# A change to a kernel

A Trainium2 kernel in raw Bass. Each change is traced through the code before it is run; then its result is given, and at the end why.

## The inputs

The reference program's inputs, by name, type and shape:

~~~text
L0_attn_x: float32 [2, 1024, 128]
L0_attn_norm_w: float32 [128]
L0_attn_Wq: float32 [128, 128]
L0_attn_Wk: float32 [128, 128]
L0_attn_Wv: float32 [128, 128]
L0_attn_Wqf: float32 [8, 16]
L0_attn_Wkf: float32 [8, 16]
L0_attn_Wout: float32 [256, 128]
L0_ffn_Wgate: float32 [128, 8]
L0_ffn_bgate: float32 [8]
L0_ffn_W1: float32 [8, 128, 256]
L0_ffn_b1: float32 [8, 256]
L0_ffn_W2: float32 [8, 128, 256]
L0_ffn_b2: float32 [8, 256]
L0_ffn_Wg: float32 [8, 256, 256]
L0_ffn_bg: float32 [8, 256]
L0_ffn_Wl: float32 [8, 256, 256]
L0_ffn_bl: float32 [8, 256]
L0_ffn_W3: float32 [8, 256, 128]
L0_ffn_b3: float32 [8, 128]
~~~

## The kernel

This version passes the check below. Parts that the changes do not touch are left out, as marked.

~~~python
from contextlib import ExitStack
import numpy as np
import concourse.bass as bass
from concourse import mybir
ALU = mybir.AluOpType
ACT = mybir.ActivationFunctionType
AX = mybir.AxisListType
F32 = mybir.dt.float32
BF16 = mybir.dt.bfloat16
B, T, D = 2, 1024, 128
H, HD = 16, 8
WINDOW = 64
CH = 128
NC = B * T // CH
GC = 4
NG = NC // GC
GT = GC * CH
UNITS = 4
UD = HD + 1
NF = UD * (UD + 1) // 2
FS = 48
SLOTW = 288
PR = 2 * FS
# ... lines 24 to 30 left out
E, F = 8, 256
TOPK = 2
N = B * T
REGION = N + CH
ROW = D + 2 * E
NT = TOPK * N // CH + E - 1
MORE = NT - E
# ... lines 38 to 87 left out
def build(nc, ins, con, out):
    with ExitStack() as ctx:
        sb = lambda n, s, d=F32: ctx.enter_context(nc.sbuf_tensor(n, s, d))
        sem = lambda n: ctx.enter_context(nc.semaphore(n))
# ... lines 92 to 96 left out
        ident = sb("ident", [128, 128])
# ... lines 98 to 120 left out
        hT = sb("hT", [D, WINDOW + N])
        kv_tok = sb("kv_tok", [CH, NC, 3, D])
        rest = sb("rest", [D, 3, GT])
        w12_ = sb("w12", [D, E * 2 * F])
        wgl_ = sb("wgl", [128, E * 2 * 2 * F])
# ... lines 126 to 133 left out
        phik = sb("phik", [CH, 2, H, FS])
        v1 = sb("v1", [CH, 2, 2, 2, SLOTW])
# ... lines 136 to 153 left out
        bgate = sb("bgate", [128, E])
        iota8 = sb("iota8", [128, E])
        tokid = sb("tokid", [CH, NC])
        before = sb("before", [128, 128], BF16)
# ... lines 158 to 178 left out
        table = sb("table", [1, 2, MORE], mybir.dt.int32)
        counts_i = sb("counts_i", [1, E], mybir.dt.int32)
        ntile_i = sb("ntile_i", [1, E], mybir.dt.int32)
        ntile = sb("ntile", [1, E])
        ends = sb("ends", [1, E])
        tmpt = sb("tmpt", [1, 4, MORE])
        cmp8 = sb("cmp8", [1, 2, MORE, E])
# ... lines 186 to 206 stand in the diff
        res = [ks_[:].rearrange("p a w h t -> p (a w h t)").bitcast(F32)[:, 2048 * k:2048 * (k + 1)].rearrange("p (c d) -> p c d", c=NC) for k in range(2)]
        ps = ctx.enter_context(nc.psum_tensor("ps", [128, 8, 512], F32))
        SQ, ST, A, OUT0, OUT1, PHI, KV, TR = range(8)
        i_in, n_in, w_in, f_in, c_in, r_in, s_in = (sem(n) for n in ("i_in", "n_in", "w_in", "f_in", "c_in", "r_in", "s_in"))
        x_in = [sem(f"x_in{g}") for g in range(NG)]
        zeroed = sem("zeroed")
        wstep, wstep_c = sem("wstep"), sem("wstep_c")
        mv_ready, ve_ready, pow_ready, rb_ready, h_ready = (sem(n) for n in ("mv_ready", "ve_ready", "pow_ready", "rb_ready", "h_ready"))
        hps_ready, hT_ready = sem("hps_ready"), sem("hT_ready")
        proj_ready, part0, rest1, part1, part2 = (sem(n) for n in ("proj_ready", "part0", "rest1", "part1", "part2"))
        kv_proj, kv_even, kv_odd = sem("kv_proj"), sem("kv_even"), sem("kv_odd")
        parts_out = [sem(f"parts_out{g}") for g in range(NG)]
        keys0_in, keys1_in, win_in, lin_in = ([sem(f"{n}{p}") for p in range(2)] for n in ("keys0_in", "keys1_in", "win_in", "lin_in"))
        sq_ready, max_done, nh_done, mneg_ready = sem("sq_ready"), sem("max_done"), sem("nh_done"), sem("mneg_ready")
        a_ready, square_done, amask_ready = sem("a_ready"), sem("square_done"), sem("amask_ready")
        phi_ready, phisq_done, inter_done = sem("phi_ready"), sem("phisq_done"), sem("inter_done")
        us, ut_done, v1_ready, phik_ready, cross_ready, kv_ready, state_done, state_zeroed = (sem(n) for n in ("us", "ut_done", "v1_ready", "phik_ready", "cross_ready", "kv_ready", "state_done", "state_zeroed"))
        st_ready, exp_done, out_ready, evac_done = sem("st_ready"), sem("exp_done"), sem("out_ready"), sem("evac_done")
        t_out, t_cat, cat_copied, wout_ready = (sem(n) for n in ("t_out", "t_cat", "cat_copied", "wout_ready"))
        den_ready, rec_ready, att_ready = (sem(n) for n in ("den_ready", "rec_ready", "att_ready"))
        xaffine, xh_ready, x1_ready, st2_done, mv2_ready, ve2_ready, rstd2_ready, h2_ready = (
            sem(n) for n in ("xaffine", "xh_ready", "x1_ready", "st2_done", "mv2_ready", "ve2_ready", "rstd2_ready", "h2_ready"))
        done = sem("done")
        settled = sem("settled")
        xin_ready = [sem(f"xin_ready{k}") for k in range(4)]
        y_out = [sem(f"y_out{k}") for k in range(4)]
        (r_logit, r_top, r_idx, r_idxf, r_oh, r_member, r_gap, r_egap, r_ws, r_w, r_w2, r_tmp, r_row, r_place, r_placed, r_slotf, r_slot,
         r_count, pos_ready, staged, scattered) = tuple(sem(n) for n in (
# ... lines 235 to 248 stand in the diff
        def values16(tile, lo, hi):
# ... lines 250 to 262 stand in the diff
                    return t
                if t not in known:
                    if t == E:
                        engine.wait_ge(table_ready, 1)
# ... lines 267 to 280 stand in the diff
        def part_of(g, t, part):
            if t == 1:
                return kp[:, part, bass.ds(g * GT + WINDOW, GT)]
            return qa[:, t // 2, part, bass.ds(g * GT, GT)]
        def pad_regions(engine):
            engine.wait_ge(tail_ready, 1)
            for e in range(E):
                row = engine.value_load(tail_i[0:1, e:e + 1], min_val=0, max_val=E * REGION - CH)
                engine.dma_start(routed[bass.ds(row, CH), :], padrows[:]).then_inc(padded, 16)
        block = ctx.enter_context(nc.Block())
        @block.sync
        def _(sp):
# ... lines 293 to 303 left out
            def router_in():
# ... lines 305 to 307 left out
                sp.dma_start(wout[:, 0, :], ins["Wout"][0:D, :]).then_inc(r_in, 16)
                sp.dma_start(wout[:, 1, :], ins["Wout"][D:2 * D, :]).then_inc(r_in, 16)
                sp.dma_start(wgate[:], ins["Wgate"]).then_inc(r_in, 16)
                sp.dma_start(bgate[:], ins["bgate"].rearrange("(a e) -> a e", a=1).to_broadcast([128, E])).then_inc(r_in, 16)
            def write_parts(g):
                sp.wait_ge(part2, 3 * (g + 1))
                for p in range(3):
                    sp.dma_start(qa_parts[p, :, :, :, g * GT:(g + 1) * GT].rearrange("d a h t -> h d a t"),
                                 qa[:, :, p, g * GT:(g + 1) * GT]).then_inc(parts_out[g], 16)
                    lo = WINDOW + g * GT if g else 0
                    sp.dma_start(k_parts[2 - p, :, :, lo:WINDOW + (g + 1) * GT].rearrange("d h t -> h d t"),
                                 kp[:, p, lo:WINDOW + (g + 1) * GT]).then_inc(parts_out[g], 16)
# ... lines 320 to 323 left out
            def load_keys(c, p, w, landed):
                for s, qp, kpp, n in RUNS:
                    lo = c * CH + w * WINDOW
                    sp.dma_start(ks[HD * s:HD * (s + n), p, w],
                                 k_parts[kpp:kpp + n, :, :, lo:lo + CH].rearrange("s d h t -> (s d) h t")).then_inc(landed, 16)
# ... lines 329 to 351 left out
            sp.wait_ge(r_in, 16 * N_R)
            sp.dma_start(routed[0:E * REGION, :].rearrange("(e r) w -> r e w", e=E)[0:CH],
                         padrows[:].rearrange("p (a w) -> p a w", a=1).to_broadcast([CH, E, ROW])).then_inc(first_padded, 16)
            for g in range(1, NG):
                sp.wait_ge(parts_out[g], 16 * WRITES)
# ... lines 357 to 378 stand in the diff
                else:
                    row = sp.value_load(table[0:1, 1, j - E:j - E + 1], min_val=0, max_val=E * REGION)
                sp.dma_start(xin[:, k, :], routed[bass.ds(row, CH), :]).then_inc(xin_ready[k], 16)
            for j in range(4):
                load_tile(j, j)
            pad_regions(sp)
            for j in range(4, E):
                load_tile(j, j % 4)
            sp.wait_ge(table_ready, 1)
            sp.wait_ge(padded, 16 * (E + 1))
            for j in range(E, NT):
                load_tile(j, j % 4)
            for k in range(4):
                sp.wait_ge(y_out[k], 16 * ((NT - k + 3) // 4))
            for g in range(NG):
                for k in range(2):
                    lo = k * N + g * GT
                    sp.dma_start(res[k][:, g * GC:(g + 1) * GC], results[lo:lo + GT, :].rearrange("(c p) d -> p c d", p=CH)).then_inc(res_in[g], 16)
# ... lines 397 to 401 left out
        def _(pe):
            mm = nc.tensor.matmul
            def weights_folded():
                pe.wait_ge(f_in, 16 * N_F)
                mm(ps[:, KV, 0:D], wfeat[:, 0, :], wfeat[:, 1, :], start=True, stop=True).then_inc(wstep, 1)
                pe.wait_ge(wstep_c, 1)
                mm(ps[:, PHI, 0:D], wqT[:], mblk[:], start=True, stop=True).then_inc(wstep, 1)
# ... lines 409 to 415 left out
            def group(g, last):
                pe.wait_ge(hT_ready, g + 1)
                if not g:
                    pe.wait_ge(w_in, 16 * N_W)
                for t, w in enumerate((wq[:], wkv[:, 0, :], wa[:])):
# ... lines 421 to 425 left out
                    mm(ps[:, SQ + t, :], w, hT[:, bass.ds(g * GT + WINDOW, GT)], start=True, stop=True).then_inc(proj_ready, 1)
                if not last:
                    transposes(g + 1)
                for cc in range(GC):
                    bank, lo = OUT0 + cc % 2, g * GT + cc * CH
# ... lines 431 to 493 left out
            def window_scores(n, u, p, i):
# ... lines 495 to 499 left out
                j, hf = u // 2, u % 2
# ... lines 501 to 506 left out
            def linear_scores(n, u, p):
                if u == 0:
                    pe.wait_ge(lin_in[p], QUARTER * (n // (2 * UNITS) + 1))
                    pe.wait_ge(keys1_in[p], QUARTER * (n // (2 * UNITS) + 1))
                if not isinstance(n, int) or n:
                    pe.wait_ge(square_done, n)
                for g in range(4):
                    t = mm(ps[:, A, g * CH:(g + 1) * CH], ks[:, p, 1, 4 * u + g, :], as_[:, p, 4 * u + g, :], start=True, stop=True)
                t.then_inc(a_ready, 1)
                if u % 2 == 0:
                    if n:
                        pe.wait_ge(phisq_done, n // 2)
                    for r in range(2):
                        t = mm(ps[0:PR, PHI, :], sums[:, r, :], as_[:, p, 4 * (u + r):4 * (u + r) + 4, :], start=r == 0, stop=r == 1)
                    t.then_inc(phi_ready, 1)
            def chunk(c, p, i):
                later, kf = folded(c)
# ... lines 524 to 529 stand in the diff
                        window_scores(n + 1, 0, 1 - p, i + p)
                    if c and u:
                        post(c, u, p)
                    pe.wait_ge(mneg_ready, n + 1)
                    if n:
                        pe.wait_ge(exp_done, n)
                    for hh in range(8):
                        h = 8 * hf + hh
                        mm(ps[:, ST, hh * WINDOW:(hh + 1) * WINDOW], ks[:, p, j, h, :], qs[:, p, h, j * WINDOW:(j + 1) * WINDOW],
                           start=(hh == 0), stop=False, skip_group_check=True)
                    for pr in range(4):
                        for part in range(2):
                            t = mm(ps[:, ST, pr * CH:(pr + 1) * CH], mneg[:, u % 2, part, pr:pr + 1].to_broadcast([128, 128]), identb[:],
                                   start=False, stop=(part == 1), skip_group_check=True)
# ... lines 544 to 565 stand in the diff
                        if pair > 1:
                            pe.wait_ge(evac_done, pair - 1)
                        if c % (T // CH):
                            pe.wait_ge(state_done, 2 * folded(c - 1)[1] + j + 1)
                        elif c:
                            pe.wait_ge(state_zeroed, 1)
                        for g in range(4):
                            t = mm(ps[32 * g:32 * g + 32, bank, 0:CH], state[:, c % 2, j, 32 * g:32 * g + 32], phiq[:, pair % 2, g, :],
                                   start=True, stop=False, skip_group_check=True)
                        t.then_inc(inter_done, 1)
                    pe.wait_ge(amask_ready, n + 1)
# ... lines 577 to 582 stand in the diff
                        at = CH + hf * WINDOW
                        t = mm(ps[32 * g:32 * g + 32, bank, at:at + WINDOW], slot32(v1[:, p, j], 8 * hf + hh),
                               pmat[:, u % 2, hh, :], start=False, stop=True, skip_group_check=True)
                    t.then_inc(out_ready, 1)
            window_scores(0, 0, 0, 0)
            linear_scores(0, 0, 0)
            for c in range(NC):
                chunk(c, c % 2, c // 2)
            for c in range(NC, NC + 2):
                for u in range(UNITS):
# ... lines 593 to 645 stand in the diff
            act.dma_start(ident[:], con["ident"]).then_inc(i_in, 16)
            act.dma_start(norm_w[:], ins["norm_w"].rearrange("(d a) -> d a", a=1)).then_inc(n_in, 16)
            for dst, src in ((wq[:], ins["Wq"]), (wkv[:, 0, :], ins["Wk"]), (wkv[:, 1, :], ins["Wv"])):
                act.dma_start(dst, src).then_inc(w_in, 16)
            act.wait_ge(n_in, 16)
            def normed(g):
                act.wait_ge(hps_ready, g + 1)
                a_(hT[:, bass.ds(g * GT + WINDOW, GT)], ps[:, TR, :], ACT.Copy, scale=norm_w[:, 0:1]).then_inc(hT_ready, 1)
            def group(g, last):
                for t in range(3):
                    if not g and t == 2:
                        act.wait_ge(wstep, 2)
                        nc.scalar.mul(wa[:], ps[:, PHI, 0:D], 0.5).then_inc(wstep_c, 1)
                    act.wait_ge(proj_ready, 3 * g + t + 1)
                    a_(part_of(g, t, 0), ps[:, SQ + t, :], ACT.Copy, scale=float(HD) ** -0.5 if t == 0 else 1.0).then_inc(part0, 1)
                for t in range(3):
                    act.wait_ge(rest1, 3 * g + t + 1)
                    nc.scalar.copy(part_of(g, t, 1), rest[:, t, :]).then_inc(part1, 1)
                if not last:
                    normed(g + 1)
                for cc in range(0, GC, 2):
                    act.wait_ge(kv_proj, g * GC + cc + 1)
                    nc.scalar.copy(kv_tok[:, g * GC + cc].rearrange("p w d -> p (w d)"), ps[:, OUT0, 0:3 * D]).then_inc(kv_even, 1)
# ... lines 669 to 671 left out
            def gap_exp(r):
                act.wait_ge(r_gap, r + 1)
                a_(egap[:], gap[:], ACT.Exp).then_inc(r_egap, 1)
            def post(c, u):
# ... lines 676 to 678 left out
                if u == 0 and has[1]:
                    if c > 1:
                        act.wait_ge(x1_ready, c - 1)
                    a_(xh[:], x_all[:, c - 1, :], ACT.Identity, scale=xscale[:, c - 1:c], bias=xbias[:, c - 1:c]).then_inc(xh_ready, 1)
                if u == 1 and (has[1] or has[2]):
                    lo, hi = (0 if has[1] else 2), (3 if has[2] else 2)
                    act.wait_ge(t_cat, c)
                    nc.scalar.copy(catT[:, lo:hi].rearrange("p k t -> p (k t)"), ps[:, TR, lo * CH:hi * CH]).then_inc(cat_copied, 1)
                if u == 3 and has[2] and c >= NC:
                    gap_exp(c - 2)
            def squares(n, u):
# ... lines 690 to 692 left out
                a_(amat[:, u % 2].rearrange("p g t -> p (g t)"), ps[:, A, :], ACT.Square).then_inc(square_done, 1)
                if u % 2 == 0:
                    act.wait_ge(phi_ready, n // 2 + 1)
                    a_(phiq[:, n // 2 % 2].rearrange("p g t -> p (g t)"), ps[0:PR, PHI, :], ACT.Square).then_inc(phisq_done, 1)
            def chunk(c, p):
                for u in range(UNITS):
# ... lines 699 to 703 left out
                    a_(pmat[:, u % 2].rearrange("p g t -> p (g t)"), ps[:, ST, :], ACT.Exp).then_inc(exp_done, 1)
                    if c < NC - 1 or u < 3:
                        squares(n + 1, (u + 1) % 4)
                    if u % 2:
                        bank, a = OUT0 + pair % 2, u // 2
# ... lines 709 to 711 left out
                        nc.scalar.copy(linT[:, p, a, :], ps[:, bank, 0:CH])
                        nc.scalar.copy(winT[:, p, :, a * WINDOW:(a + 1) * WINDOW],
                                       ps[:, bank, CH:2 * CH].rearrange("p (k t) -> p k t", k=2)).then_inc(evac_done, 1)
            act.wait_ge(xaffine, 1)
            squares(0, 0)
            for c in range(NC):
                chunk(c, c % 2)
# ... lines 719 to 751 stand in the diff
            v = nc.vector
            v.memset(hT[:, 0:WINDOW], 0.0).then_inc(settled, 1)
            var = mv[:, :, 1]
            def statistics(g):
                at = slice(g * GC, (g + 1) * GC)
# ... lines 757 to 765 left out
                v.tensor_scalar(vareps[:, 1, at], var[:, at], 1.0 + EPS_RMS, EPS_RMS * EPS_LN, ALU.mult, ALU.add).then_inc(ve_ready, 1)
            def residual_affine():
                dve.wait_ge(pow_ready, NG + 1)
                v.scalar_tensor_tensor(out=xbias[:], in0=mv[:, :, 0], scalar=-1.0, in1=rstd[:], op0=ALU.mult, op1=ALU.mult)
                v.tensor_scalar(xscale[:], rstd[:], 1.0, None, ALU.add).then_inc(xaffine, 1)
            def weights_masked():
                dve.wait_ge(f_in, 16 * N_F)
                dve.wait_ge(wstep, 1)
                v.tensor_tensor(mblk[:], ps[:, KV, 0:D], blockdiag[:], ALU.mult).then_inc(wstep_c, 1)
            def key_features(c, p):
                later, kf = folded(c)
# ... lines 777 to 781 left out
                if later:
                    if kf:
                        dve.wait_ge(cross_ready, kf)
                        dve.wait_ge(phik_ready, kf)
                    v.tensor_copy(u_tok[:, :, 1:UD].rearrange("p (a g r) d -> p a r g d", a=2, g=4),
                                  kv_tok[:, c, 0, :].rearrange("p (a r g d) -> p a r g d", a=2, r=2, g=4)).then_inc(us, 1)
                for w in range(2):
                    t = v.tensor_copy(values16(v1[:, p, w], 0, HD), kv_tok[:, c, 2 - w, :].rearrange("p (a r g d) -> p a r g d", a=2, r=2, g=4))
                t.then_inc(v1_ready, 1)
                if later:
                    dve.wait_ge(us, kf * 2 + 1)
                    v.tensor_reduce(usum[:], u_tok[:], AX.X, ALU.add).then_inc(us, 1)
                    dve.wait_ge(us, kf * 2 + 2)
                    v.scalar_tensor_tensor(out=ut[:], in0=u_tok[:], scalar=2.0, in1=usum[:].to_broadcast([CH, H, UD]),
                                           op0=ALU.mult, op1=ALU.subtract).then_inc(ut_done, 1)
                    dve.wait_ge(ut_done, kf + 1)
                    v.tensor_tensor(phik[:, p, :, 0:UD], ut[:], u_tok[:], ALU.mult).then_inc(phik_ready, 1)
            def rows(g):
# ... lines 800 to 802 left out
                for cc in range(GC):
                    at = g * GC + cc
# ... lines 805 to 938 left out
            def maxima(n, b, between=None):
# ... lines 940 to 948 left out
                v.tensor_scalar(mneg[:, b, 0], mrow[:], -1.0, None, ALU.mult).then_inc(nh_done, 1)
                dve.wait_ge(nh_done, n + 1)
                v.scalar_tensor_tensor(out=mneg[:, b, 1], in0=mrow[:], scalar=-1.0, in1=mneg[:, b, 0],
                                       op0=ALU.mult, op1=ALU.subtract).then_inc(mneg_ready, 1)
            def chunk(c, p, i):
                later, kf = folded(c)
                for u in range(UNITS):
                    n = c * UNITS + u
                    def next_state():
# ... lines 958 to 960 left out
                        dve.wait_ge(kv_ready, UNITS * kf + u + 1)
# ... lines 962 to 964 left out
                        v.tensor_tensor(grf(state[:, (c + 1) % 2, a])[:, :, :, 0:UD], grf(ps[0:PR, KV, 8 * a * UD:8 * (a + 1) * UD]),
                                        grf(statemask[:]), ALU.mult).then_inc(state_done, 1)
# ... lines 967 to 984 left out
            v.scalar_tensor_tensor(out=tail_i[:], in0=region0[0:1, :], scalar=float(CH), in1=count[0:1, :],
                                   op0=ALU.add, op1=ALU.max).then_inc(tail_ready, 1)
            link(v.tensor_tensor(ntile[:], count[0:1, :], region0[0:1, :], ALU.subtract))
            link(v.tensor_scalar(ntile[:], ntile[:], -1.0, None, ALU.add))
# ... lines 989 to 991 left out
            link(v.tensor_tensor_scan(ends[:], ntile[:], ntile[:], 0.0, ALU.add, ALU.bypass))
# ... lines 993 to 996 left out
            link(v.tensor_reduce(tmpt[:, 1], cmp8[:, 0], AX.X, ALU.add))
            link(v.tensor_tensor(cmp8[:, 1], cmp8[:, 0], e3(ntile[:]), ALU.mult))
            link(v.tensor_reduce(tmpt[:, 2], cmp8[:, 1], AX.X, ALU.add))
            link(v.tensor_tensor(tmpt[:, 0], tmpt[:, 0], tmpt[:, 2], ALU.subtract))
            link(v.tensor_scalar(tmpt[:, 0], tmpt[:, 0], float(CH), float(CH), ALU.mult, ALU.add))
# ... lines 1002 to 1050 stand in the diff
                v.tensor_tensor(res[0][:, at], res[0][:, at], res[1][:, at], ALU.add).then_inc(res_sum, 1)
                dve.wait_ge(res_sum, g + 1)
                v.tensor_tensor(x_all[:, at], x_all[:, at], res[0][:, at], ALU.add).then_inc(out_sum, 1)
        @block.gpsimd
        def _(pool):
            q = nc.gpsimd
            q.memset(minus_half[:], -0.5).then_inc(zeroed, 1)
            q.memset(v1[:], 0.0).then_inc(zeroed, 1)
            q.memset(kp[:, :, 0:WINDOW], 0.0).then_inc(zeroed, 1)
            pool.wait_ge(zeroed, 3)
            q.memset(values16(v1[:].rearrange("p k w a x -> p (k w a) x"), HD, UD), 1.0).then_inc(zeroed, 1)
            for g in range(NG):
                at = slice(g * GC, (g + 1) * GC)
                pool.wait_ge(ve_ready, g + 1)
                q.tensor_tensor(rboth[:, at], vareps[:, 1, at], minus_half[:, at], ALU.pow).then_inc(pow_ready, 1)
                if g == 0:
                    q.memset(state[:], 0.0).then_inc(zeroed, 1)
                    q.memset(phik[:], 0.0).then_inc(zeroed, 1)
                    q.memset(u_tok[:, :, 0:1], 1.0).then_inc(zeroed, 1)
            for g in range(NG):
                for t in range(1, 3):
                    pool.wait_ge(part1, 3 * g + t + 1)
                    q.tensor_tensor(part_of(g, t, 2), rest[:, t, :], part_of(g, t, 1), ALU.subtract).then_inc(part2, 1)
                if g == 0:
                    q.tensor_scalar(vareps[:, 0, :], mv[:, :, 1], EPS_LN, None, ALU.add).then_inc(rb_ready, 1)
                    pool.wait_ge(rb_ready, 1)
                    q.tensor_tensor(rstd[:], vareps[:, 0, :], minus_half[:], ALU.pow).then_inc(pow_ready, 1)
            def cross_products(c, p, part):
                if part == 0:
                    pool.wait_ge(us, folded(c)[1] * 2 + 1)
                at = UD
# ... lines 1082 to 1086 left out
                if part:
                    t.then_inc(cross_ready, 1)
            def scatter(b, k):
                q.indirect_dma_start(routed, bass.IndirectOffsetOnAxis(slot[:, b, k:k + 1], 0), routed_row[:, b, :], None).then_inc(scattered[b], 16)
# ... lines 1091 to 1119 left out
            def chunk(c, p, i):
                for u in range(UNITS):
# ... lines 1122 to 1127 left out
                    if u == 0 and c == T // CH - 1:
# ... lines 1129 to 1132 left out
            cross_products(0, 0, 0)
            cross_products(0, 0, 1)
            for c in range(NC):
                chunk(c, c % 2, c // 2)
            for c in range(NC, NC + 2):
# ... lines 1138 to 1151 stand in the diff
    arrays = {k: np.ascontiguousarray(inputs[v]) for k, v in _NAMES.items()}
    arrays["WqT"] = np.ascontiguousarray(np.transpose(inputs["L0_attn_Wq"]))
# ... lines 1154 to 1159 stand in the diff
    for group, aps, pre in ((arrays, ins, "in_"), (con, cin, "const_")):
        for k, a in group.items():
            feed[pre + k] = a
            aps[k] = nc.dram_tensor(pre + k, a.shape, mybir.dt.from_np(a.dtype), kind="ExternalInput").ap()
    out = nc.dram_tensor("out", (B, T, D), F32, kind="ExternalOutput").ap()
    build(nc, ins, cin, out)
    r = _run(nc, [feed], core_ids=[0])
    return r.results[0]["out"]
~~~

## The check

Each version is built for the chip and then run in the instruction-level simulator with its race detector on. The run must end, and the outputs must be finite and agree with the reference within bounds. A version can fail by a data race, a semaphore race, a deadlock, NaN or inf, wrong values, a read of memory that it has not written, or a refusal by the build. The simulator fills memory that was never written with NaN and refuses most reads of bytes that still belong to an earlier tile.

## Change 1, to the kernel above

~~~diff
--- before.py
+++ after.py
@@ -186,21 +186,15 @@
         tail_i = sb("tail_i", [1, E], mybir.dt.int32)
         w12 = w12_[:].rearrange("p (e f) -> p e f", e=E)
         wgl = wgl_[:].rearrange("p (e k f) -> p e k f", e=E, k=2)
-        b12 = sb("b12", [128, E, 2 * F])
         b3 = sb("b3", [128, E, D])
-        late0 = kv_tok[:].rearrange("p c w d -> p (c w d)")
-        bgl = late0[:, 0:E * 2 * F].rearrange("p (e f) -> p e f", e=E)
-        w3 = late0[:, E * 2 * F:E * 2 * F + E * 2 * D].rearrange("p (e k d) -> p e k d", e=E, k=2)
-        x12, glb = (hT[:, o:o + 1024].rearrange("p (a f) -> p a f", a=2) for o in (0, 1024))
+        w3 = sb("w3", [128, E, 2, D])
+        biasT = sb("biasT", [128, E, 8])
+        bcol = sb("bcol", [128, 4, 8])
         late2 = qas_[:].rearrange("p a w h t -> p (a w h t)").bitcast(F32)
-        z = late2[:, 0:512].rearrange("p (a f) -> p a f", a=2)
-        og = late2[:, 512:1024].rearrange("p (a f) -> p a f", a=2)
-        oT = late2[:, 1024:1536].rearrange("p (a k t) -> p a k t", a=2, k=2)
-        sg = late2[:, 1536:2048].rearrange("p (a f) -> p a f", a=2)
-        yw = late2[:, 2048:2560].rearrange("p (a d) -> p a d", a=4)
-        late3 = rest[:].rearrange("p c t -> p (c t)")
-        zxT = late3[:, 0:768].rearrange("p (a k t) -> p a k t", a=2, k=3)
-        yb = late3[:, 768:1024].rearrange("p (a d) -> p a d", a=2)
+        xT = late2[:, 0:256].rearrange("p (a t) -> p a t", a=2)
+        x2, z, sg, o = (late2[:, b:b + 512].rearrange("p (a h t) -> p a h t", a=2, h=2) for b in (512, 1024, 1536, 2048))
+        yw = late2[:, 2560:3072].rearrange("p (a d) -> p a d", a=4)
+        yb = late2[:, 3072:3328].rearrange("p (a d) -> p a d", a=2)
         xin = sb("xin", [CH, 4, ROW])
         mweight = sb("mweight", [CH, 4])
         mrowid = sb("mrowid", [CH, 4], mybir.dt.uint32)
@@ -235,14 +229,14 @@
              "r_logit", "r_top", "r_idx", "r_idxf", "r_oh", "r_member", "r_gap", "r_egap", "r_ws", "r_w", "r_w2", "r_tmp", "r_row", "r_place",
              "r_placed", "r_slotf", "r_slot", "r_count", "pos_ready", "staged")) + ([sem("scattered0"), sem("scattered1")],)
         tab, tail_ready, table_ready, padded, first_padded = sem("tab"), sem("tail_ready"), sem("table_ready"), sem("padded"), sem("first_padded")
-        e_in, b_in = sem("e_in"), sem("b_in")
-        (tzx_ready, zx_copied, x12_ready, x12_added, z_ready, meta_copied, gl_ready, gl_added, silu_done, o_ready, to_ready,
-         oT_copied, y_ready, y_added, y_weighted) = (sem(n) for n in (
-             "tzx_ready", "zx_copied", "x12_ready", "x12_added", "z_ready", "meta_copied", "gl_ready", "gl_added",
-             "silu_done", "o_ready", "to_ready", "oT_copied", "y_ready", "y_added", "y_weighted"))
+        e_in = sem("e_in")
+        (tx_ready, xT_copied, bcol_ready, x2_ready, x1w_ready, x2_added, z_ready, meta_copied, g_ready, l_ready, silu_done, o_ready,
+         y_ready, y_added, y_weighted) = (sem(n) for n in (
+             "tx_ready", "xT_copied", "bcol_ready", "x2_ready", "x1w_ready", "x2_added", "z_ready", "meta_copied", "g_ready", "l_ready",
+             "silu_done", "o_ready", "y_ready", "y_added", "y_weighted"))
         res_in = [sem(f"res_in{g}") for g in range(NG)]
         res_sum, out_sum = sem("res_sum"), sem("out_sum")
-        TZX, X12, Y, TO, GL = SQ, ST, A, PHI, OUT0
+        TX, X2, X1, G, L, Y = SQ, ST, A, OUT0, OUT1, PHI
         def slot32(tile, h):
             lo = 128 * (h // 4 % 2) + 32 * (h % 4)
             return tile[:, h // 8, lo:lo + 32]
@@ -250,13 +244,6 @@
             return tile.rearrange("p a (r x) -> p a r x", r=2)[:, :, :, 0:128].rearrange("p a r (g f) -> p a r g f", f=32)[:, :, :, :, lo:hi]
         def folded(c):
             return c % (T // CH) != T // CH - 1, c - c // (T // CH)
-        def settle(engine):
-            engine.wait_ge(settled, 1)
-        def computed(engine, value):
-            if not isinstance(value, int):
-                value = engine.snap(engine.to_reg(value))
-            settle(engine)
-            return value
         def run_steps(engine, step, places=()):
             def expert_of(t):
                 if t < E:
@@ -267,14 +254,14 @@
                     known[t] = engine.value_load(table[0:1, 0, t - E:t - E + 1], min_val=0, max_val=E - 1)
                 return known[t]
             known = {}
-            for j in range(-2, NT + 2):
+            for j in range(-2, NT + 1):
                 for d in places:
                     if 0 <= j + d < NT:
                         expert_of(j + d)
                 step(j, j % 4, lambda d: (j + d) // 4, lambda d: expert_of(j + d))
                 known.pop(j - 3, None)
         x_dram = ins["x"].rearrange("b (c p) d -> p (b c) d", p=CH)
-        N_W, N_F, N_C, N_R = 3, 4, 4, 12
+        N_W, N_F, N_C, N_R, N_E = 3, 4, 4, 12, 10
         WRITES = 6
         QUARTER = 16 * len(RUNS)
         split = lambda n: ins[n].rearrange("(a e) f -> a e f", a=1).to_broadcast([128, E, ins[n].shape[1]])
@@ -357,22 +344,18 @@
             pieces = [(w12[:, :, 0:F], ins["W1"].rearrange("e d f -> d e f"), e_in), (w12[:, :, F:], ins["W2"].rearrange("e d f -> d e f"), e_in)] + [
                 (wgl[:, :, k, lo:lo + F], ins[n][:, k * 128:(k + 1) * 128, :].rearrange("e d f -> d e f"), e_in)
                 for k in range(2) for lo, n in ((0, "Wg"), (F, "Wl"))] + [
-                (b12[:, :, 0:F], split("b1"), b_in), (b12[:, :, F:], split("b2"), b_in), (b3[:], split("b3"), b_in)]
+                (w3[:, :, k, :], ins["W3"][:, k * 128:(k + 1) * 128, :].rearrange("e d f -> d e f"), e_in) for k in range(2)] + [
+                (b3[:], split("b3"), e_in), (biasT[:], ins["biasT"].rearrange("p (e c) -> p e c", e=E), e_in)]
             for c in range(2, NC):
                 load_stack(c)
                 for dst, src, got in pieces[c - 3:c - 2] if c >= 3 else ():
                     sp.dma_start(dst, src).then_inc(got, 16)
-            sp.wait_ge(v1_ready, NC)
-            sp.dma_start(bgl[:, :, 0:F], split("bg")).then_inc(b_in, 16)
-            sp.dma_start(bgl[:, :, F:], split("bl")).then_inc(b_in, 16)
-            for k in range(2):
-                sp.dma_start(w3[:, :, k, :], ins["W3"][:, k * 128:(k + 1) * 128, :].rearrange("e d f -> d e f")).then_inc(b_in, 16)
             sp.dma_start(routed[E * REGION:E * REGION + CH, :], padrows[:]).then_inc(padded, 16)
             for p in range(2):
                 sp.wait_ge(scattered[p], 16 * NC)
             def load_tile(j, k):
                 if j >= 4:
-                    sp.wait_ge(tzx_ready, j - 1)
+                    sp.wait_ge(tx_ready, j - 3)
                     sp.wait_ge(meta_copied, j - 3)
                 if j < E:
                     row = j * REGION
@@ -524,6 +507,18 @@
                 for u in range(UNITS):
                     n = c * UNITS + u
                     j, hf, pair = u // 2, u % 2, n // 2
+                    pe.wait_ge(v1_ready, c + 1)
+                    if later:
+                        pe.wait_ge(phik_ready, kf + 1)
+                        pe.wait_ge(cross_ready, kf + 1)
+                        if u % 2 == 0 and (kf or u):
+                            pe.wait_ge(state_done, 2 * kf + j)
+                        for g in range(2 * hf, 2 * hf + 2):
+                            at = 4 * j + g
+                            t = mm(ps[0:PR, KV, 2 * at * UD:2 * (at + 1) * UD], phik[:, p, 2 * at:2 * at + 2, :].rearrange("p h f -> p (h f)"),
+                                   v1[:, p, 1, j, :].rearrange("p (r x) -> p r x", r=2)[:, :, 32 * g:32 * g + UD],
+                                   start=c % (T // CH) == 0 and at == 0, stop=True, skip_group_check=True)
+                        t.then_inc(kv_ready, 1)
                     if u < 3:
                         window_scores(n + 1, u + 1, p, i)
                     elif c < NC - 1:
@@ -544,22 +539,6 @@
                     t.then_inc(st_ready, 1)
                     if c and u == 0:
                         post(c, u, p)
-                    if u < 3:
-                        linear_scores(n + 1, u + 1, p)
-                    elif c < NC - 1:
-                        linear_scores(n + 1, 0, 1 - p)
-                    pe.wait_ge(v1_ready, c + 1)
-                    if later:
-                        pe.wait_ge(phik_ready, kf + 1)
-                        pe.wait_ge(cross_ready, kf + 1)
-                        if u % 2 == 0 and (kf or u):
-                            pe.wait_ge(state_done, 2 * kf + j)
-                        for g in range(2 * hf, 2 * hf + 2):
-                            at = 4 * j + g
-                            t = mm(ps[0:PR, KV, 2 * at * UD:2 * (at + 1) * UD], phik[:, p, 2 * at:2 * at + 2, :].rearrange("p h f -> p (h f)"),
-                                   v1[:, p, 1, j, :].rearrange("p (r x) -> p r x", r=2)[:, :, 32 * g:32 * g + UD],
-                                   start=c % (T // CH) == 0 and at == 0, stop=True, skip_group_check=True)
-                        t.then_inc(kv_ready, 1)
                     bank = OUT0 + pair % 2
                     if u % 2 == 0:
                         pe.wait_ge(phisq_done, pair + 1)
@@ -577,6 +556,10 @@
                     for g in range(4):
                         mm(ps[32 * g:32 * g + 32, bank, 0:CH], slot32(v1[:, p, 1], 4 * u + g), amat[:, u % 2, g, :],
                            start=False, stop=True, skip_group_check=True)
+                    if u < 3:
+                        linear_scores(n + 1, u + 1, p)
+                    elif c < NC - 1:
+                        linear_scores(n + 1, 0, 1 - p)
                     pe.wait_ge(exp_done, n + 1)
                     for hh in range(8):
                         g, r = hh % 4, hh // 4
@@ -593,53 +576,53 @@
                     post(c, u, c % 2)
             pe.wait_ge(x1_ready, NC)
             pe.wait_ge(r_count, NC)
-            pe.wait_ge(e_in, 16 * 6)
-            pe.wait_ge(b_in, 16 * 7)
-            def rhs(ap):
+            pe.wait_ge(e_in, 16 * N_E)
+            def flat(ap):
                 return ap.rearrange("p a f -> p (a f)")
             def step(j, k, turn, expert):
-                static = isinstance(j, int)
-                on = lambda d: not static or 0 <= j + d < NT
-                if (on(0) or on(2)) and not (static and j == -2):
-                    pe.wait_ge(zx_copied, j + 2)
-                if on(0):
-                    pe.wait_ge(z_ready, j + 1)
-                    for s in range(2):
-                        t = nc.tensor.transpose(ps[:, TZX, s * CH:(s + 1) * CH], z[:, k % 2, s * CH:(s + 1) * CH], ident[:])
+                on = lambda d: 0 <= j + d < NT
+                half = lambda h: slice(h * 128, (h + 1) * 128)
+                if on(1):
+                    e, q = expert(1), (k + 1) % 2
+                    pe.wait_ge(xT_copied, j + 2)
+                    if j >= 0:
+                        pe.wait_ge(z_ready, 2 * (j + 1))
+                    for h in range(2):
+                        t = mm(ps[:, X2, half(h)], flat(w12[:, bass.ds(e, 1), F + h * 128:F + (h + 1) * 128]), xT[:, q, :], start=True, stop=True)
+                    t.then_inc(x2_ready, 1)
+                    for h in range(2):
+                        t = mm(ps[:, X1, half(h)], flat(w12[:, bass.ds(e, 1), half(h)]), xT[:, q, :], start=True, stop=True)
+                    t.then_inc(x1w_ready, 1)
+                if on(-1):
+                    e, q = expert(-1), (k + 1) % 2
+                    pe.wait_ge(o_ready, 2 * j)
+                    if j > 1:
+                        pe.wait_ge(y_added, j - 1)
+                    for h in range(2):
+                        t = mm(ps[:, Y, 0:D], o[:, q, h, :], flat(w3[:, bass.ds(e, 1), h, :]), start=(h == 0), stop=(h == 1))
+                    t.then_inc(y_ready, 1)
                 if on(2):
                     pe.wait_ge(xin_ready[(k + 2) % 4], 16 * (turn(2) + 1))
-                    t = nc.tensor.transpose(ps[:, TZX, 2 * CH:3 * CH], xin[:, (k + 2) % 4, 0:D], ident[:])
-                if on(0) or on(2):
-                    t.then_inc(tzx_ready, 1)
-                if on(1):
-                    pe.wait_ge(zx_copied, computed(pe, j + 2))
-                    if not static or j >= 0:
-                        pe.wait_ge(x12_added, computed(pe, j + 1))
-                    mm(ps[:, X12, :], zxT[:, (k + 1) % 2, 2, :], rhs(w12[:, bass.ds(expert(1), 1), :]), start=True, stop=True).then_inc(x12_ready, 1)
-                if on(-2):
-                    pe.wait_ge(oT_copied, computed(pe, j - 1))
-                    if not static or j > 2:
-                        pe.wait_ge(y_added, computed(pe, j - 2))
-                    e = expert(-2)
-                    for s in range(2):
-                        t = mm(ps[:, Y, 0:D], oT[:, k % 2, s, :], rhs(w3[:, bass.ds(e, 1), s, :]), start=(s == 0), stop=(s == 1))
-                    t.then_inc(y_ready, 1)
+                    if j > -2:
+                        pe.wait_ge(xT_copied, j + 2)
+                    nc.tensor.transpose(ps[:, TX, 0:CH], xin[:, (k + 2) % 4, 0:D], ident[:]).then_inc(tx_ready, 1)
                 if on(0):
-                    pe.wait_ge(zx_copied, computed(pe, j + 3))
-                    if not static or j > 0:
-                        pe.wait_ge(gl_added, computed(pe, j))
-                    e = expert(0)
-                    for s in range(2):
-                        t = mm(ps[:, GL, :], zxT[:, k % 2, s, :], rhs(wgl[:, bass.ds(e, 1), s, :]), start=(s == 0), stop=(s == 1))
-                    t.then_inc(gl_ready, 1)
-                if on(-1):
-                    pe.wait_ge(o_ready, j)
-                    if not static or j > 1:
-                        pe.wait_ge(oT_copied, j - 1)
-                    for s in range(2):
-                        t = nc.tensor.transpose(ps[:, TO, s * CH:(s + 1) * CH], og[:, (k + 1) % 2, s * CH:(s + 1) * CH], ident[:])
-                    t.then_inc(to_ready, 1)
-            run_steps(pe, step, (-2, 0, 1))
+                    e, q = expert(0), k % 2
+                    pe.wait_ge(z_ready, 2 * (j + 1))
+                    if j:
+                        pe.wait_ge(silu_done, 2 * j)
+                    for h in range(2):
+                        for r in range(2):
+                            t = mm(ps[:, G, half(h)], flat(wgl[:, bass.ds(e, 1), r, half(h)]), z[:, q, r, :], start=(r == 0), stop=(r == 1))
+                        t.then_inc(g_ready, 1)
+                    if j:
+                        pe.wait_ge(o_ready, 2 * j)
+                    for h in range(2):
+                        for r in range(2):
+                            t = mm(ps[:, L, half(h)], flat(wgl[:, bass.ds(e, 1), r, F + h * 128:F + (h + 1) * 128]), z[:, q, r, :],
+                                   start=(r == 0), stop=(r == 1))
+                        t.then_inc(l_ready, 1)
+            run_steps(pe, step, (1,))
         @block.scalar
         def _(act):
             a_ = nc.scalar.activation
@@ -719,33 +702,34 @@
             for c in range(NC, NC + 2):
                 for u in range(UNITS):
                     post(c, u)
+            act.wait_ge(e_in, 16 * N_E)
             def step(j, k, turn, expert):
-                static = isinstance(j, int)
-                on = lambda d: not static or 0 <= j + d < NT
-                if on(-2):
-                    act.wait_ge(to_ready, j - 1)
-                    if not static or j > 3:
-                        act.wait_ge(y_ready, j - 3)
-                    nc.scalar.copy(oT[:, k % 2].rearrange("p a t -> p (a t)"), ps[:, TO, 0:F]).then_inc(oT_copied, 1)
-                if on(0) or on(2):
-                    act.wait_ge(tzx_ready, j + 3)
-                    if not static or j > -1:
-                        act.wait_ge(x12_ready, j + 1)
-                    if not static or j > 1:
-                        act.wait_ge(gl_ready, j - 1)
-                    lo, hi = (0 if on(0) else 2), (3 if on(2) else 2)
-                    nc.scalar.copy(zxT[:, k % 2, lo:hi, :].rearrange("p k t -> p (k t)"), ps[:, TZX, lo * CH:hi * CH]).then_inc(zx_copied, 1)
+                on = lambda d: 0 <= j + d < NT
+                half = lambda h: slice(h * 128, (h + 1) * 128)
+                if on(1):
+                    m, q = (k + 1) % 4, (k + 1) % 2
+                    act.wait_ge(bcol_ready, j + 2)
+                    act.wait_ge(x2_ready, j + 2)
+                    for h in range(2):
+                        a_(x2[:, q, h, :], ps[:, X2, half(h)], ACT.Identity, bias=bcol[:, m, h:h + 1]).then_inc(x2_added, 1)
+                if on(2):
+                    act.wait_ge(tx_ready, j + 3)
+                    if j >= 0:
+                        act.wait_ge(x1w_ready, j + 1)
+                    nc.scalar.copy(xT[:, k % 2, :], ps[:, TX, 0:CH]).then_inc(xT_copied, 1)
                 if on(-1):
-                    act.wait_ge(gl_added, j)
-                    if not static or j > 2:
-                        act.wait_ge(o_ready, j - 2)
-                    a_(sg[:, (k + 1) % 2, :], glb[:, (k + 1) % 2, 0:F], ACT.Silu).then_inc(silu_done, 1)
-                if on(-2):
-                    act.wait_ge(y_added, j - 1)
-                    act.wait_ge(meta_copied, j - 1)
-                    if not static or j >= 6:
-                        act.wait_ge(y_out[(k + 2) % 4], 16 * turn(-2))
-                    a_(yw[:, (k + 2) % 4, :], yb[:, k % 2, :], ACT.Copy, scale=mweight[:, (k + 2) % 4:(k + 2) % 4 + 1]).then_inc(y_weighted, 1)
+                    m = (k + 3) % 4
+                    act.wait_ge(y_added, j)
+                    act.wait_ge(meta_copied, j)
+                    if j >= 5:
+                        act.wait_ge(y_out[m], 16 * turn(-1))
+                    a_(yw[:, m, :], yb[:, (k + 1) % 2, :], ACT.Copy, scale=mweight[:, m:m + 1]).then_inc(y_weighted, 1)
+                if on(0):
+                    if j > 1:
+                        act.wait_ge(o_ready, 2 * (j - 1))
+                    for h in range(2):
+                        act.wait_ge(g_ready, 2 * j + h + 1)
+                        a_(sg[:, k % 2, h, :], ps[:, G, half(h)], ACT.Silu, bias=bcol[:, k, 4 + h:5 + h]).then_inc(silu_done, 1)
             run_steps(act, step)
         @block.vector
         def _(dve):
@@ -1002,49 +986,50 @@
             link(v.scalar_tensor_tensor(out=tmpt[:, 3], in0=tmpt[:, 1], scalar=float(REGION), in1=tmpt[:, 0], op0=ALU.mult, op1=ALU.add))
             link(v.tensor_scalar(table[:, 0, :], tmpt[:, 1], float(E - 1), None, ALU.min))
             v.tensor_scalar(table[:, 1, :], tmpt[:, 3], float(E * REGION), None, ALU.min).then_inc(table_ready, 1)
-            dve.wait_ge(b_in, 16 * 7)
+            dve.wait_ge(e_in, 16 * N_E)
             def flat(ap):
                 return ap.rearrange("p a f -> p (a f)")
             def step(j, k, turn, expert):
-                static = isinstance(j, int)
-                on = lambda d: not static or 0 <= j + d < NT
+                on = lambda d: 0 <= j + d < NT
+                half = lambda h: slice(h * 128, (h + 1) * 128)
                 if on(-1):
-                    dve.wait_ge(gl_ready, computed(dve, j))
-                    e = expert(-1)
+                    m, q = (k + 3) % 4, (k + 1) % 2
+                    if j > 2:
+                        dve.wait_ge(y_ready, j - 2)
+                    for h in range(2):
+                        dve.wait_ge(silu_done, 2 * (j - 1) + h + 1)
+                        dve.wait_ge(l_ready, 2 * (j - 1) + h + 1)
+                        v.scalar_tensor_tensor(out=o[:, q, h, :], in0=ps[:, L, half(h)], scalar=bcol[:, m, 6 + h:7 + h], in1=sg[:, q, h, :],
+                                               op0=ALU.add, op1=ALU.mult).then_inc(o_ready, 1)
+                if on(1):
+                    m, q = (k + 1) % 4, (k + 1) % 2
+                    dve.wait_ge(bcol_ready, j + 2)
+                    dve.wait_ge(x1w_ready, j + 2)
+                    if j > 0:
+                        dve.wait_ge(l_ready, 2 * j)
+                    for h in range(2):
+                        dve.wait_ge(x2_added, 2 * (j + 1) + h + 1)
+                        v.scalar_tensor_tensor(out=z[:, q, h, :], in0=ps[:, X1, half(h)], scalar=bcol[:, m, 2 + h:3 + h], in1=x2[:, q, h, :],
+                                               op0=ALU.add, op1=ALU.mult).then_inc(z_ready, 1)
+                if on(-1):
                     q = (k + 1) % 2
-                    if not static or j > 2:
-                        dve.wait_ge(silu_done, j - 2)
-                        dve.wait_ge(o_ready, j - 2)
-                    v.tensor_tensor(glb[:, q, :], ps[:, GL, :], flat(bgl[:, bass.ds(e, 1), :]), ALU.add).then_inc(gl_added, 1)
-                    dve.wait_ge(silu_done, j)
-                    dve.wait_ge(gl_added, j)
-                    if not static or j > 2:
-                        dve.wait_ge(to_ready, j - 2)
-                    v.tensor_tensor(og[:, q, :], sg[:, q, :], glb[:, q, F:], ALU.mult).then_inc(o_ready, 1)
+                    dve.wait_ge(y_ready, j)
+                    if j > 2:
+                        dve.wait_ge(y_weighted, j - 2)
+                    v.tensor_tensor(yb[:, q, :], ps[:, Y, 0:D], flat(b3[:, bass.ds(expert(-1), 1), :]), ALU.add).then_inc(y_added, 1)
                 if on(1):
-                    dve.wait_ge(x12_ready, computed(dve, j + 2))
-                    q = (k + 1) % 2
-                    e = expert(1)
-                    if not static or j > 0:
-                        dve.wait_ge(z_ready, j)
-                    v.tensor_tensor(x12[:, q, :], ps[:, X12, :], flat(b12[:, bass.ds(e, 1), :]), ALU.add).then_inc(x12_added, 1)
-                if on(-2):
-                    dve.wait_ge(y_ready, computed(dve, j - 1))
-                    if not static or j > 3:
-                        dve.wait_ge(y_weighted, computed(dve, j - 3))
-                    v.tensor_tensor(yb[:, k % 2, :], ps[:, Y, 0:D], flat(b3[:, bass.ds(expert(-2), 1), :]), ALU.add).then_inc(y_added, 1)
-                if on(1):
-                    dve.wait_ge(x12_added, j + 2)
-                    if not static or j > 0:
-                        dve.wait_ge(tzx_ready, j + 2)
-                    v.tensor_tensor(z[:, q, :], x12[:, q, 0:F], x12[:, q, F:], ALU.mult).then_inc(z_ready, 1)
-                    m = (k + 1) % 4
-                    if not static or j >= 3:
+                    m, e = (k + 1) % 4, expert(1)
+                    dve.wait_ge(tx_ready, j + 2)
+                    if j >= 3:
                         dve.wait_ge(y_weighted, j - 2)
                         dve.wait_ge(y_out[m], 16 * turn(1))
                     v.tensor_copy(mweight[:, m:m + 1], xin[:, m, bass.ds(e + D, 1)])
                     v.tensor_copy(mrowid[:, m:m + 1], xin[:, m, bass.ds(e + (D + E), 1)]).then_inc(meta_copied, 1)
-            run_steps(dve, step, (-2, -1, 1))
+                if on(2):
+                    if j >= 2:
+                        dve.wait_ge(silu_done, 2 * (j - 1))
+                    v.tensor_copy(bcol[:, (k + 2) % 4, :], flat(biasT[:, bass.ds(expert(2), 1), :])).then_inc(bcol_ready, 1)
+            run_steps(dve, step, (2,))
             for g in range(NG):
                 at = slice(g * GC, (g + 1) * GC)
                 dve.wait_ge(res_in[g], 32)
@@ -1138,14 +1123,14 @@
                 for u in range(UNITS):
                     post(c, u, c % 2, c // 2)
             def step(j, k, turn, expert):
-                if not isinstance(j, int) or 0 <= j - 2 < NT:
-                    m = (k + 2) % 4
-                    pool.wait_ge(y_weighted, computed(pool, j - 1))
+                if 0 <= j - 1 < NT:
+                    m = (k + 3) % 4
+                    pool.wait_ge(y_weighted, j)
                     q.indirect_dma_start(results, bass.IndirectOffsetOnAxis(mrowid[:, m:m + 1], 0), yw[:, m, :], None,
                                          bounds_check=RESULTS - 1, oob_is_err=False).then_inc(y_out[m], 16)
             run_steps(pool, step)
 _NAMES = {"x": "L0_attn_x", "norm_w": "L0_attn_norm_w", "Wq": "L0_attn_Wq", "Wk": "L0_attn_Wk", "Wv": "L0_attn_Wv", "Wout": "L0_attn_Wout",
-          **{n: "L0_ffn_" + n for n in ("Wgate", "bgate", "W1", "b1", "W2", "b2", "Wg", "bg", "Wl", "bl", "W3", "b3")}}
+          **{n: "L0_ffn_" + n for n in ("Wgate", "bgate", "W1", "W2", "Wg", "Wl", "W3", "b3")}}
 def kernel(**inputs):
     import concourse.bacc as _bacc
     from concourse.bass_utils import run_bass_kernel_spmd as _run
@@ -1154,6 +1139,8 @@
     arrays["WqfT"] = np.ascontiguousarray(np.tile(np.transpose(inputs["L0_attn_Wqf"]), (1, H)))
     arrays["WkfT"] = np.ascontiguousarray(np.tile(np.transpose(inputs["L0_attn_Wkf"]), (1, H)))
     arrays["Wout"] = np.ascontiguousarray(arrays["Wout"].reshape(2, 2, 2, 4, HD, D).transpose(0, 1, 3, 2, 4, 5).reshape(2 * D, D))
+    biases = np.stack([inputs["L0_ffn_" + n].reshape(E, 2, 128) for n in ("b2", "b1", "bg", "bl")], 1)
+    arrays["biasT"] = np.ascontiguousarray(np.transpose(biases, (3, 0, 1, 2)).reshape(128, E * 8))
     con = constants()
     nc = _bacc.Bacc("TRN2", target_bir_lowering=False, num_devices=1)
     feed, ins, cin = {}, {}, {}
~~~

### Trace

1. Hunks in order.
 - Buffers: `b12` is dropped. `w3`, `biasT` and `bcol` are added. `late2` (over `qas_`) is recut into `xT, x2, z, sg, o, yw, yb`. The aliases over `kv_tok`, `hT` and `rest` go.
 - Semaphores and banks: `b_in` goes and new names appear. TX=0, X2=1, X1=2, G=3, L=4, Y=5.
 - `settle`/`computed` go. `run_steps` ends at NT. `N_E` = 10.
 - SP: ten pieces on `e_in`; `load_tile` waits `tx_ready, j - 3`.
 - PE chunk: the KV block moves to the front and `linear_scores` moves behind the `amat` matmuls.
 - The PE, ACT, DVE and Pool expert steps are rewritten with features on partitions. The host builds `biasT`.

2. Space. `b12` frees 8*512*4 = 16384 bytes per partition. `w3` takes 8*2*128*4 = 8192, `biasT` 256, `bcol` 128. The total shrinks. `late2` now reaches float 3328, where 2560 was used. The declaration of `qas_` is left out; its readers index two parities, two halves, 16 heads and 128 tokens of a 2-byte type, like `ks_`, which `res` cuts into 4096 floats. The seven views (0:256, 512:1024, 1024:1536, 1536:2048, 2048:2560, 2560:3072, 3072:3328) do not overlap.

3. Loads. `pieces` holds 2+4+2+2 = 10 entries. c = 3..15 offers 13 slots, so all ten are issued, and 16*10 is reached. `w3` no longer lies on `kv_tok`, so dropping SP's `wait_ge(v1_ready, NC)` exposes nothing there.

4. Bias layout. The stack of b2, b1, bg, bl becomes [128, E, 4, 2], so columns 0:2 are b2, 2:4 b1, 4:6 bg and 6:8 bl. The uses `h`, `2 + h`, `4 + h`, `6 + h` agree. Matmul shapes: W2 [d,f] with xT [d,tok] gives [f,tok]; `o` [f,tok] with W3 [f,d] gives [tok,d]. The values are right.

5. Does the moved KV block deadlock? At u=2 PE waits `state_done` 2kf+1, produced after `kv_ready` 4kf+2, which PE gives at u=1. Before that wait PE has also issued window_scores for u=2 and all of u=1. At u=0 it needs `v1_ready`, `phik_ready` and `cross_ready` for chunk c. DVE's placement of `key_features` is left out. Chunk 0's cross products sit before Pool's loop, which suggests production one chunk ahead. No printed line shows a cycle. `linear_scores(n+1)` now follows the `amask_ready` n+1 wait, which rests on square n, made by ACT one turn earlier; it still precedes the `exp_done` wait. ACT does exp(n), then squares(n+1), so both move.

6. Expert loop, first trips. NT = 4096/128+7 = 39, j = -2..39.
 - j=-2: PE transposes tile 0 (`tx_ready` 1); ACT waits j+3 = 1 and gives `xT_copied` 1; DVE writes `bcol` for tile 0 (`bcol_ready` 1).
 - j=-1: PE waits `xT_copied` 1, fills X2 and X1 and gives `x2_ready` 1, `x1w_ready` 1. ACT waits `bcol_ready` 1 and `x2_ready` 1, and makes `x2_added` 2. DVE makes `z_ready` 2.
 - j=0: PE waits `z_ready` 2 for X2/X1 of tile 1, transposes tile 2, then waits `z_ready` 2 and writes G and L for tile 0.
 - Last, j=39: tile 38 only. `o_ready` 78 needs `silu_done` 78 and `l_ready` 78, both given at j=38. Pool waits `y_weighted` 39 and scatters tile 38. The counts close.

7. Middle trip, j=10 (k=2).
 - PE tile 11 waits `z_ready` 22, so both readers of X2/X1 for tile 10 are past (`z` waited each `x2_added`). Y for tile 9 waits `o_ready` 20, DVE's first work in step 10, whose inputs are from step 9.
 - ACT overwrites xT slot 0 (tile 12 over 10) after `x1w_ready` 11, which includes tile 10. `sg` slot 0 waits `o_ready` 18, covering tile 8.
 - DVE `z` slot 1 waits `l_ready` 20, covering tile 9's L, which PE issues after its G; matmuls complete in order.
 - `mweight` slot 3 waits `y_weighted` 8 and `y_out[3]` 16*2, after tiles 3 and 7. ACT's `yw` slot 1 waits 16*2, after tiles 1 and 5. Both match.

8. Can `bcol` be overwritten early? The write for tile 12 replaces tile 8. `silu_done` 18 covers ACT's last read. DVE's own read in `o` of tile 8 is covered because DVE has waited `y_ready` 10, given by PE after `o_ready` 20. Reading a fresh `bcol` as a scalar on DVE is fenced by `bcol_ready, j + 2`, which matters because the Trainium skill's VectorE page says the DRAIN does not make a same-engine read-after-write safe.

9. Registers and first bank use. PE loads tile j+1 and pops j-3, so experts j-1..j+1 are held. DVE loads j+2 and reads j+2, j+1, j-1. OUT1 is newly used as L; ACT's last evacuation precedes its `xT` copy in program order, and PE waits for that copy. The stationary operand now has a register offset; the printed lines do not settle its lowering.

10. Bank access inside a tile. X2 and X1 increment once, after both halves, so no reader enters a bank still being written. G differs:
 `for h in range(2): ... t = mm(ps[:, G, half(h)], ...)` with `t.then_inc(g_ready, 1)` inside the h loop. ACT has `act.wait_ge(g_ready, 2 * j + h + 1)` and then reads `ps[:, G, half(h)]`. For j=0, h=0: `g_ready` = 1 releases ACT to read columns 0:128 of bank 3. PE's next instruction, with no wait between, is the start=True matmul to columns 128:256 of bank 3 (1 KiB of one 2 KiB bank in all), on all 128 partitions. Does anything hold PE? The next wait, `o_ready`, comes after the h loop and only for j > 0. Nothing orders the two.

11. L repeats it in bank 4: `l_ready` increments after half 0. DVE, having `silu_done` 2(j-1)+1, reads `ps[:, L, half(0)]`, while PE may still be writing half 1. Its overlap depends on when the silu ends.

12. Do disjoint columns save it? The Trainium skill's PSUM page says two engines on one bank and quadrant at once collide even at different columns, and that guarding must be by bank and quadrant. The kernel itself guards so: at kf=0, u=2, PE waits `state_done` 1 before writing the other half of bank KV, a wait disjoint bytes would not need. So the suspicion in step 10 stands.

13. Weighing. Values, counts, slots and space hold on the printed lines. The fault met first is tile 0's G bank: PE writes half 1 while ACT is released onto half 0, in every one of 39 tiles; L follows. The forecast is a PSUM bank conflict. The remaining doubt is whether the detector judges by bank or by byte.

Verdict before the run: it fails with a data race (chance of passing: 27 in 100).

### Result

The version was refused by the build.

~~~text
AssertionError: a register-held lhsT / LDWEIGHTS address is not supported with float32 operands
  line 384, in build: @block.tensor
  line 625, in _: run_steps(pe, step, (1,))
  line 261, in run_steps: step(j, j % 4, lambda d: (j + d) // 4, lambda d: expert_of(j + d))
  line 591, in step: t = mm(ps[:, X2, half(h)], flat(w12[:, bass.ds(e, 1), F + h * 128:F + (h + 1) * 128]), xT[:, q, :], start=True, stop=True)
~~~

## Trying a fix

The message refuses the X2 matmul of the PE step: its lhsT is `flat(w12[:, bass.ds(e, 1), ...])`, and the build takes no register-held address for a float32 stationary operand. The step runs first for tile 0, where `expert_of` returns an integer; from tile E = 8 it returns a `value_load` of `table`, so `e` is a register. The change turned the product round: before, the weights were the moving operand and only `zxT` was stationary. The same slip stands in the X1, G and L matmuls. Y is sound, since `o` is stationary and `w3` moves. Features must stay on partitions for the bias columns, so the weights must stay stationary, at static addresses. `kv_tok` is free after `v1_ready` NC and holds 6144 floats, exactly four slots of 512 + 1024. Pool, which only scatters here, can copy each expert's weights there ahead of PE.

~~~diff
--- before.py
+++ after.py
@@ -189,4 +189,7 @@
         b3 = sb("b3", [128, E, D])
         w3 = sb("w3", [128, E, 2, D])
+        late0 = kv_tok[:].rearrange("p c w d -> p (c w d)")
+        now12 = late0[:, 0:8 * F].rearrange("p (a f) -> p a f", a=4)
+        nowgl = late0[:, 8 * F:24 * F].rearrange("p (a k f) -> p a k f", a=4, k=2)
         biasT = sb("biasT", [128, E, 8])
         bcol = sb("bcol", [128, 4, 8])
@@ -230,5 +233,5 @@
              "r_placed", "r_slotf", "r_slot", "r_count", "pos_ready", "staged")) + ([sem("scattered0"), sem("scattered1")],)
         tab, tail_ready, table_ready, padded, first_padded = sem("tab"), sem("tail_ready"), sem("table_ready"), sem("padded"), sem("first_padded")
-        e_in = sem("e_in")
+        e_in, now_ready = sem("e_in"), sem("now_ready")
         (tx_ready, xT_copied, bcol_ready, x2_ready, x1w_ready, x2_added, z_ready, meta_copied, g_ready, l_ready, silu_done, o_ready,
          y_ready, y_added, y_weighted) = (sem(n) for n in (
@@ -584,13 +587,14 @@
                 half = lambda h: slice(h * 128, (h + 1) * 128)
                 if on(1):
-                    e, q = expert(1), (k + 1) % 2
+                    m, q = (k + 1) % 4, (k + 1) % 2
+                    pe.wait_ge(now_ready, 2 * (j + 2))
                     pe.wait_ge(xT_copied, j + 2)
                     if j >= 0:
                         pe.wait_ge(z_ready, 2 * (j + 1))
                     for h in range(2):
-                        t = mm(ps[:, X2, half(h)], flat(w12[:, bass.ds(e, 1), F + h * 128:F + (h + 1) * 128]), xT[:, q, :], start=True, stop=True)
+                        t = mm(ps[:, X2, half(h)], now12[:, m, F + h * 128:F + (h + 1) * 128], xT[:, q, :], start=True, stop=True)
                     t.then_inc(x2_ready, 1)
                     for h in range(2):
-                        t = mm(ps[:, X1, half(h)], flat(w12[:, bass.ds(e, 1), half(h)]), xT[:, q, :], start=True, stop=True)
+                        t = mm(ps[:, X1, half(h)], now12[:, m, half(h)], xT[:, q, :], start=True, stop=True)
                     t.then_inc(x1w_ready, 1)
                 if on(-1):
@@ -608,5 +612,5 @@
                     nc.tensor.transpose(ps[:, TX, 0:CH], xin[:, (k + 2) % 4, 0:D], ident[:]).then_inc(tx_ready, 1)
                 if on(0):
-                    e, q = expert(0), k % 2
+                    q = k % 2
                     pe.wait_ge(z_ready, 2 * (j + 1))
                     if j:
@@ -614,5 +618,5 @@
                     for h in range(2):
                         for r in range(2):
-                            t = mm(ps[:, G, half(h)], flat(wgl[:, bass.ds(e, 1), r, half(h)]), z[:, q, r, :], start=(r == 0), stop=(r == 1))
+                            t = mm(ps[:, G, half(h)], nowgl[:, k, r, half(h)], z[:, q, r, :], start=(r == 0), stop=(r == 1))
                         t.then_inc(g_ready, 1)
                     if j:
@@ -620,5 +624,5 @@
                     for h in range(2):
                         for r in range(2):
-                            t = mm(ps[:, L, half(h)], flat(wgl[:, bass.ds(e, 1), r, F + h * 128:F + (h + 1) * 128]), z[:, q, r, :],
+                            t = mm(ps[:, L, half(h)], nowgl[:, k, r, F + h * 128:F + (h + 1) * 128], z[:, q, r, :],
                                    start=(r == 0), stop=(r == 1))
                         t.then_inc(l_ready, 1)
@@ -1129,5 +1133,13 @@
                     q.indirect_dma_start(results, bass.IndirectOffsetOnAxis(mrowid[:, m:m + 1], 0), yw[:, m, :], None,
                                          bounds_check=RESULTS - 1, oob_is_err=False).then_inc(y_out[m], 16)
-            run_steps(pool, step)
+                if 0 <= j + 2 < NT:
+                    s, e = (k + 2) % 4, expert(2)
+                    if j >= 2:
+                        pool.wait_ge(l_ready, 2 * (j - 1))
+                    q.tensor_copy(now12[:, s:s + 1, :], w12[:, bass.ds(e, 1), :]).then_inc(now_ready, 1)
+                    q.tensor_copy(nowgl[:, s:s + 1, :, :], wgl[:, bass.ds(e, 1), :, :]).then_inc(now_ready, 1)
+            pool.wait_ge(e_in, 16 * N_E)
+            pool.wait_ge(v1_ready, NC)
+            run_steps(pool, step, (2,))
 _NAMES = {"x": "L0_attn_x", "norm_w": "L0_attn_norm_w", "Wq": "L0_attn_Wq", "Wk": "L0_attn_Wk", "Wv": "L0_attn_Wv", "Wout": "L0_attn_Wout",
           **{n: "L0_ffn_" + n for n in ("Wgate", "bgate", "W1", "W2", "Wg", "Wl", "W3", "b3")}}
~~~

All four stationary operands become static. Pool copies tile j+2 in step j; PE waits for both copies of tile j+1. A slot is rewritten only after `l_ready` 2(j-1), which closes tile j-2, and these waits form no cycle. No SBUF is added and one semaphore replaces `b_in`. The risks are Pool's register-held source, the first use of banks by the experts, and above all the half-bank release of G and L, which the refusal hid. Chance of passing: 57 in 100.

The patched version failed with a data race.

~~~text
PsumBankConflict: PSUM bank conflict (core 0): Activation READ(ps) and the earlier PE WRITE(ps) both use PSUM bank 3, partitions 0-31, and nothing orders them: the earlier instruction is PE instruction #3133 and engine Activation is only synchronized with PE instructions through #3131. Two engines may not access one 2048-byte PSUM bank within the same 32-partition quadrant at the same time, reads included and whether or not their bytes overlap (here partitions 0-127 on PE and 0-127 on Activation): the bank is one single-ported RAM per partition and the hardware does not arbitrate. On trn2 the NEFF runs to completion and NRT reports TRAINIUM_NC_ERROR_TYPE_PSUM_COLLISION (NRT_EXEC_COMPLETED_WITH_ERR, code 1004), a colliding read can return corrupted data and a colliding Activation or DVE write is mostly dropped; measured for every pairing of a PE write, an Activation read or write and a DVE read or write in one block, clean across quadrants and across banks. Order the two with a semaphore wait, or put them on different banks. (neuron-cc's scheduler fences such pairs, in a pass concours
~~~

### A second try, on top of the first

The first fault is gone: the build accepts static stationary addresses and the run reaches the expert loop, where the fault it hid now shows. That is the one steps 10 to 12 found. Bank 3 is OUT0, here G. PE raises `g_ready` after each half, and ACT waits `2 * j + h + 1`. Half 0 is two matmuls, r = 0 and 1, so #3131 is likely the second of them, while #3133 ends half 1 in the same bank and ACT has not waited for it. Bank L repeats it: DVE waits `2 * (j - 1) + h + 1` on `l_ready`. Each reader must wait for both halves before its first read: `2 * (j + 1)` on `g_ready` for tile j, `2 * j` on `l_ready` for tile j-1. X2, X1, Y and TX release only whole writes. Raising the two waits keeps every increment and every other count. The message's closing parenthesis is cut.

~~~diff
--- before.py
+++ after.py
@@ -733,5 +733,5 @@
                         act.wait_ge(o_ready, 2 * (j - 1))
                     for h in range(2):
-                        act.wait_ge(g_ready, 2 * j + h + 1)
+                        act.wait_ge(g_ready, 2 * (j + 1))
                         a_(sg[:, k % 2, h, :], ps[:, G, half(h)], ACT.Silu, bias=bcol[:, k, 4 + h:5 + h]).then_inc(silu_done, 1)
             run_steps(act, step)
@@ -1003,5 +1003,5 @@
                     for h in range(2):
                         dve.wait_ge(silu_done, 2 * (j - 1) + h + 1)
-                        dve.wait_ge(l_ready, 2 * (j - 1) + h + 1)
+                        dve.wait_ge(l_ready, 2 * j)
                         v.scalar_tensor_tensor(out=o[:, q, h, :], in0=ps[:, L, half(h)], scalar=bcol[:, m, 6 + h:7 + h], in1=sg[:, q, h, :],
                                                op0=ALU.add, op1=ALU.mult).then_inc(o_ready, 1)
~~~

ACT now enters G, and DVE enters L, only after both halves are written. In the other direction PE already waits `silu_done` 2j before G and `o_ready` 2j before L, so each bank has one user at a time. No cycle arises: PE's `o_ready` 2j rests on L of tile j-1, issued a step earlier. What stays open is the copies in `late0`, which this run had barely reached, and the attention's left-out reads of banks that the experts take over. Chance of passing: 80 in 100.

The patched version passed the check.

The run confirms both repairs for the check, though the patched version was not run on a chip. The static operands cure the refusal for the check, and the two raised waits cure the bank conflict. What the raised waits remove is the fault itself: ACT's read of G half 0 during PE's write of half 1, and the same for DVE in L. That nothing reads `kv_tok` after `v1_ready` reaches NC, and that the attention is done with the banks the experts take over, rest partly on left-out lines. For `kv_tok` the printed support is that the kernel before the change overwrote it after the same wait. The first cause's "only `zxT` was stationary" is false: `oT` was the stationary operand of Y.

## Why change 1 failed

The deciding rule is the builder's own: a float32 `lhsT` must have an address known when the kernel is built. Before the change every register-selected weight went in as the moving operand, through `rhs(...)`, and the stationary tiles sat at fixed slots.

The second fault falls under the rule of step 12. Before the change `gl_ready` and `x12_ready` each rose once, after the whole write of their bank.

On a chip. The build refuses this version, so no program exists and nothing reaches a chip.

The trace in hindsight. Step 9 met the deciding change and left it: "The stationary operand now has a register offset; the printed lines do not settle its lowering." Step 13 then gave it no weight and ranked a run-time overlap first, although a refusal by the build precedes any run.

The diff gave a warning. Only the new X2, X1, G and L calls put `bass.ds(e, 1)` first, with tiles made by the `F32` default. Step 4 checked those shapes for value and not for operand legality.

Steps 10 to 12 hold. The first try's run stopped at the overlap in bank G, which also settles the doubt of step 13: for two engines in PSUM the detector judges by bank and quadrant, not by byte. The overlap in L was not reported by itself.

To carry over. When a change swaps matmul operands, check which one now carries a register-held offset and in what dtype: this builder refuses it for a float32 `lhsT` and accepts it for the moving operand in this kernel's expert matmuls. Trace to the first tile whose index really comes from `value_load`, here tile 8. Then check that no semaphore lets one engine into a PSUM bank and quadrant while another engine may still access them with nothing to order the two, even at other columns.
